# A change to a kernel

A Trainium2 kernel in raw Bass. Each change is traced through the code before it is run; then its result is given, and at the end why.

## The inputs

From the reference program:

~~~python
kernel_name = 'mk_macaron_d1_jaxref_r8_05fe4f'
~~~

The reference program's inputs, by name, type and shape:

~~~text
L0_attn_x: float32 [8, 512, 128]
L0_attn_Wq: float32 [128, 128]
L0_attn_Wk: float32 [128, 64]
L0_attn_Wv: float32 [128, 64]
L0_attn_Wo: float32 [128, 128]
L0_attn_head_scales: float32 [8]
L0_attn_head_dirs: float32 [8, 3]
L0_ffn_gate_w: float32 [16, 128]
L0_ffn_w1: float32 [16, 128, 512]
L0_ffn_w2: float32 [16, 512, 128]
~~~

## The kernel

This version passes the check below. Parts that the changes do not touch are left out, as marked.

~~~python
from contextlib import ExitStack
import numpy as np
import concourse.bass as bass
from concourse import mybir
F32 = mybir.dt.float32
BF16 = mybir.dt.bfloat16
I32 = mybir.dt.int32
ALU = mybir.AluOpType
ACT = mybir.ActivationFunctionType
X = mybir.AxisListType.X
P = 128
B, T, D = 8, 512, 128
TOKENS = B * T
TILES = TOKENS // P
TB = T // P
H, KV, HD = 8, 4, 16
G = H // KV
SINKS = 4
E, FF = 16, 512
CAP = 320
# ... lines 21 to 23 left out
FC = FF // P
ROW = D + 4
MEAN, RSTD, WEIGHT, TOKEN = D, D + 1, D + 2, D + 3
NOWHERE = 8000.0
EPS = 1e-5
SCALE = 0.25
MASKED = -1e30
# ... lines 31 to 33 left out
KR = NP * HD
MR = KV * 3
# ... lines 36 to 39 left out
    def add(name, a):
        a = np.ascontiguousarray(a, np.float32).reshape(P, -1)
        tabs[name] = a
        cols[name] = a.shape[1]
# ... lines 44 to 65 left out
    own = np.where(p[None, :] <= q[:, None], 0.0, MASKED)
# ... lines 67 to 89 left out
        self.sem, self.base, self.local, self.turn = sem, 0, 0, None
    def enter(self, turn, per):
        self.base, self.local, self.turn, self.per = self.value(), 0, turn, per
    def leave(self, turns):
        assert self.local == self.per, (self.sem, self.local, self.per)
        self.base, self.local, self.turn = self.base + turns * self.per, 0, None
# ... lines 96 to 101 left out
class Bank:
    def __init__(self):
        self.last = None
    def take(self, eng, i, sem, reads, wait=lambda eng, s, value: eng.wait_ge(s, value)):
        if self.last is not None:
            s, value, at = self.last
            v = value(at if isinstance(at, int) == isinstance(i, int) else i - 1)
            if not isinstance(v, int) or v > 0:
                wait(eng, s, v)
        self.last = (sem, reads, i)
    def drain(self, eng, i):
        s, value, at = self.last
        eng.wait_ge(s, value(at if isinstance(at, int) else i - 1))
def macaron(nc, x, Wq, Wk, Wv, Wo, head_scales, head_dirs, gate_w, w1, w2, out):
# ... lines 116 to 131 left out
    with ctx:
        def sb(name, shape, dt=F32):
            return ctx.enter_context(nc.sbuf_tensor(name, shape, dt))
        def sem(name):
            return ctx.enter_context(nc.semaphore(name))
        cft = sb("cft", [P, cf.shape[1]])
        cht = sb("cht", [P, ch.shape[1]], BF16)
        tab = {k: cft[:, a:b] for k, (a, b) in at.items()}
        tab16 = {k: cht[:, a:b] for k, (a, b) in ath.items()}
        ident, identb = tab["ident"], tab16["identb"]
# ... lines 142 to 147 left out
        gwT = sb("gwT", [P, E])
# ... lines 149 to 153 left out
        stats = sb("stats", [P, TB, 6])
        mv = [sb(f"mv{i}", [P, TB, 2]) for i in range(2)]
        veps = sb("veps", [P, TB])
        rstd = [sb(f"rstd{i}", [P, TB]) for i in range(2)]
        nbias = sb("nbias", [P, TB])
        xn = sb("xn", [P, TB, D])
        xnT = sb("xnT", [P, TB, P])
        lmax = sb("lmax", [P, TB])
        ldiff = sb("ldiff", [P, TB, E])
        lexp = sb("lexp", [P, TB, E])
        lsum = sb("lsum", [P, TB])
        cand = sb("cand", [P, TB, E])
        first = sb("first", [P, TB])
        onehot = sb("onehot", [P, TB, E], BF16)
        place = sb("place", [P, TB, E])
        base = sb("base", [P, E])
        slot = sb("slot", [P, TB])
        limit = sb("limit", [P, TB])
        valid = sb("valid", [P, TB])
        tok_now = sb("tok_now", [P, TB])
        slot_i = [sb(f"slot_i{i}", [P, TB], I32) for i in range(2)]
        pay = [sb(f"pay{i}", [P, TB, ROW]) for i in range(2)]
# ... lines 176 to 213 left out
        pskT = sb("pskT", [H * SINKS, P])
        vsink = sb("vsink", [H * SINKS, G, P])
        probs = [sb(f"probs{i}", [P, KV, 2, G, P]) for i in range(2)]
        ou = sb("ou", [P, G, P])
        rden = sb("rden", [P, G, KV])
        on = sb("on", [P, D])
        oT = sb("oT", [P, P])
        sc = [ctx.enter_context(nc.psum_tensor(f"sc{i}", [P, 2, 512], F32)) for i in range(2)]
        b4, b5, b6, b7 = (ctx.enter_context(nc.psum_tensor(f"b{i}", [P, 512], F32)) for i in (4, 5, 6, 7))
# ... lines 223 to 242 left out
        r_var = sem("r_var")
        r_rstd = sem("r_rstd")
        r_shift = sem("r_shift")
        r_xn = sem("r_xn")
        r_turned = sem("r_turned")
        r_xnT = sem("r_xnT")
        r_logits = sem("r_logits")
        r_diff = sem("r_diff")
        r_exp = sem("r_exp")
        r_onehot = sem("r_onehot")
        r_rank = sem("r_rank")
        r_based = sem("r_based")
        r_slots = sem("r_slots")
        r_payx = sem("r_payx")
        scattered = [sem("scattered0"), sem("scattered1")]
# ... lines 258 to 293 left out
        ps_turned = sem("ps_turned")
        ps_copied = sem("ps_copied")
        st_ready = sem("st_ready")
        st_exp = sem("st_exp")
        pv_ready = sem("pv_ready")
        u_copied = sem("u_copied")
        u_turned = sem("u_turned")
        o_normed = sem("o_normed")
        o_turned = sem("o_turned")
        o_copied = sem("o_copied")
        wo_ready = sem("wo_ready")
        x_added = sem("x_added")
        N_WEIGHTS = 7
        ST = TB - 1
        def wait(eng, s, value):
            if not isinstance(value, int) or value > 0:
                eng.wait_ge(s, value)
        def wait_apart(eng, s, value):
            if isinstance(value, int):
                return wait(eng, s, value)
            value = eng.to_reg(value)
            eng.wait_ge(tables_in, 48)
            eng.wait_ge(s, value)
        def has(i, n):
            return not isinstance(i, int) or 0 <= i < n
# ... lines 319 to 337 left out
            for c, per in counts:
                c.leave((hi - lo) // 2)
            for i in range(hi, stop):
                step(i, i // 2, i % 2)
# ... lines 342 to 349 stand in the diff
            half, h = HD // 2, H + KV
            two = slice(2 * u, 2 * u + 2)
            v.tensor_tensor(roped[:, two], qkv[:, two], cos4[:, two].unsqueeze(2).to_broadcast([P, 2, h, HD]), ALU.mult)
            v.tensor_tensor(rtmp[:, two, :, 0:half], qkv[:, two, :, half:], sin4[:, two, 0:half].unsqueeze(2).to_broadcast([P, 2, h, half]), ALU.mult)
            link(v.tensor_tensor(rtmp[:, two, :, half:], qkv[:, two, :, 0:half], sin4[:, two, half:].unsqueeze(2).to_broadcast([P, 2, h, half]), ALU.mult))
            v.tensor_tensor(roped[:, two], roped[:, two], rtmp[:, two], ALU.add).then_inc(a_roped, 1)
        block = ctx.enter_context(nc.Block())
        @block.sync
        def _(sp):
# ... lines 359 to 361 left out
            sp.dma_start(cht[:, :], ch_d).then_inc(tables_in, 16)
# ... lines 363 to 374 left out
            sp.dma_start(wqkv[:, 0:D], Wq).then_inc(weights_in, 16)
            sp.dma_start(wqkv[:, D:D + KV * HD], Wk).then_inc(weights_in, 16)
            sp.dma_start(wqkv[:, D + KV * HD:2 * D], Wv).then_inc(weights_in, 16)
# ... lines 378 to 416 left out
            for b in range(B):
                wait(sp, x1_in, 16 * b)
# ... lines 419 to 421 left out
            for b in range(B):
                sp.wait_ge(x_added, TB * (b + 1))
                sp.dma_start(out_b[b], xall[:, TB * b:TB * (b + 1), :]).then_inc(out_written, 16)
            experts(1)
            for u in range(2):
                sp.wait_ge(e_scattered[u], 16 * PC * PAIRS)
        @block.tensor
# ... lines 429 to 465 stand in the diff
            def experts(phase):
                g0 = PAIRS * phase
                def turn_in(p):
                    g = p + g0
                    wait(pe, e_rows, (max(g - 2, g0) if isinstance(p, int) else g - 2) * PC)
                    for c in range(PC):
                        pe.wait_ge(e_xn, g * PC + (c + 1))
                        last = turn(b4[:, P * c:P * (c + 1)] if c < 4 else b5[:, 0:P], en[:, c, :], ident)
                    last.then_inc(e_turned, 1)
                def up(p, a):
# ... lines 476 to 479 left out
                    for f in range(FC):
                        wait(pe, e_gelu, (g * 2 + a - 1) * FC + f + 1)
                        mm(hid[f], w1s[a][:, P * f:P * (f + 1)], enT[:, :, HALF * a:HALF * (a + 1)],
                           start=True, stop=True).then_inc(e_hid, 1)
                def down(p, a):
                    g = p + g0
                    pe.wait_ge(w2_in[a], (g + 1) * 16)
                    wait(pe, e_yT[a], g)
                    for f in range(FC):
                        pe.wait_ge(e_gelu, (g * 2 + a) * FC + f + 1)
                        last = mm(yps[a], w2s[a][:, f, :], hT[a][:, f, :], start=(f == 0), stop=(f == FC - 1))
                    last.then_inc(e_yps[a], 1)
                def turn_back(p):
# ... lines 493 to 499 left out
                    for c in range(PC):
                        last = turn(b4[:, P * c:P * (c + 1)] if c < 4 else b5[:, 0:P], yT[:, c, :], ident)
# ... lines 502 to 535 left out
            def a_turn(bb, b):
                bank6.take(pe, b, a_xnT, lambda b: b + 4)
                for t in range(TB):
                    pe.wait_ge(a_xn, bb * TB + (t + 1))
                    last = turn(b6[:, P * t:P * (t + 1)], an[:, t, :], ident)
                last.then_inc(a_turned, 1)
            def a_project(bb, b, half):
                pe.wait_ge(a_xnT, bb + 1)
                bank6.take(pe, b, a_qkv_copied, lambda b: (b + 2) * 2 + half + 1)
                for u in range(2):
                    last = mm(b6[:, 2 * D * u:2 * D * (u + 1)], anT[:, 2 * half + u, :], wqkv[:, :],
                              start=(u == 0), stop=(u == 1), skip_group_check=True)
                last.then_inc(a_qkv, 1)
            def turn_q(n, t, bb, b, d):
                pe.wait_ge(a_stacked, bb * 2 + (t // 2 + 1))
                bank4.take(pe, b, q_copied, lambda b: b * TB + d + 1)
                for h in range(H):
                    last = turn(b4h[0:KR, P * h:P * (h + 1)], qs[:, t, h, :], identb)
                last.then_inc(q_turned, 1)
            def turn_k(n, t, b, d):
                bank4.take(pe, b, k_copied, lambda b: b * TB + d + 1)
                for j in range(KV):
                    last = turn(b4h[0:KR, P * j:P * (j + 1)], ks[:, t, j, :], identb)
                last.then_inc(k_turned, 1)
            def scores(n, t):
                pe.wait_ge(k_copied, n + 1)
                lo = 0 if t else P
                for h in range(2):
                    wait(pe, st_exp, n * 2 + h - 3)
                    for jj in range(2):
                        j = 2 * h + jj
                        bank = sc[h][:, jj, :].rearrange("p (g k) -> p g k", g=G)
                        for g in range(G):
                            last = mm(bank[:, g, lo:2 * P], qT[0:KR, j, g, t, :],
# ... lines 570 to 572 left out
            def sink_scores(t, b):
# ... lines 574 to 577 left out
                for h in range(H):
                    last = mm(cols[:, h, :], qT[0:KR, h // G, h % G, t, :], kT[0:KR, h // G, 0, 0:SINKS],
                              start=(t > 1 and h == 0), stop=(h == H - 1), skip_group_check=True)
                last.then_inc(sink_ready, 1)
            def turned_scores(n, t, h, more):
# ... lines 583 to 585 left out
                for jj in range(2):
                    j = 2 * h + jj
                    bank = sc[h][:, jj, :].rearrange("p (b g q) -> p b g q", b=2, g=G)
# ... lines 589 to 591 left out
                    for kb in range(lo, 2):
                        last = mm(bank[:, kb], kT[:, j, t - 1 + kb, :], qT[:, j, :, t, :], start=False, stop=(kb == 1), skip_group_check=True)
                last.then_inc(st_ready, 1)
            def turn_max(n, b, d):
                pe.wait_ge(nm_split, n + 1)
                bank6.take(pe, b, nm_copied, lambda b: b * TB + d + 1)
                for g in range(G):
                    last = turn(b6h[KR:KR + MR, P * g:P * (g + 1)], nm3[:, g].rearrange("p k c -> p (k c)"), identb)
                last.then_inc(nm_turned, 1)
            def turn_sinks(t, bb, b):
                pe.wait_ge(ps_exp, bb * ST + t)
                bank6.take(pe, b, ps_copied, lambda b: b * ST + t if t < ST else b * ST)
                turn(b6[0:H * SINKS, 0:P], psk[t % 2][:, :], ident).then_inc(ps_turned, 1)
# ... lines 605 to 609 left out
            def values(n, t, h, bb):
                if h == 0:
                    pe.wait_ge(v_copied, n + 1)
                    wait(pe, u_copied, n)
                pe.wait_ge(st_exp, n * 2 + h + 1)
                first = 0 if t else 1
                for kb in range(first, 2):
                    for j in (2 * h, 2 * h + 1):
                        last = mm(b5[2 * HD * j:2 * HD * (j + 1), 0:G * P], vaug[:, t - 1 + kb, j, :],
                                  probs[t % 2][:, j, kb].rearrange("p g q -> p (g q)"),
                                  start=(kb == first), stop=(t == 0 and kb == 1), skip_group_check=True)
                if h == 1:
                    if t:
                        pe.wait_ge(ps_copied, bb * ST + t)
                        pe.wait_ge(a_vsink, bb + 1)
                        for g in range(G):
                            last = mm(b5[:, P * g:P * (g + 1)], vsink[:, g, :], pskT[:, :], start=False, stop=(g == G - 1), skip_group_check=True)
                    last.then_inc(pv_ready, 1)
            def turn_sums(n, b, d):
                pe.wait_ge(u_copied, n + 1)
                bank6.take(pe, b, o_normed, lambda b: b * TB + d + 1)
                for g in range(G):
                    last = turn(b6[:, P * g:P * (g + 1)], ou[:, g, :], ident)
                last.then_inc(u_turned, 1)
            def turn_out(n, b, d):
                pe.wait_ge(o_normed, n + 1)
                bank4.take(pe, b, o_copied, lambda b: b * TB + d + 1)
                turn(b4[:, 0:P], on[:, :], ident).then_inc(o_turned, 1)
            def project(n, b, d):
                pe.wait_ge(o_copied, n + 1)
                bank7.take(pe, b, x_added, lambda b: b * TB + d + 1)
                mm(b7[:, 0:D], oT[:, :], wo[:, :], start=True, stop=True).then_inc(wo_ready, 1)
            def step(b):
                for t in range(TB):
                    k = b * TB + t
                    c, d, e, f = k + 1, k + 2, k - 1, k - 2
                    tc, td, te = (t + 1) % TB, (t + 2) % TB, (t - 1) % TB
# ... lines 647 to 657 left out
                    if has(f, TILES):
                        turn_sums(f, b, t - 2)
                    if has(k, TILES):
                        turned_scores(k, t, 0, has(c, TILES))
                    if has(e, TILES):
                        values(e, te, 0, be)
                    if has(d, TILES):
                        turn_k(d, td, b, t + 2)
                    if has(k, TILES):
# ... lines 667 to 674 stand in the diff
                        turn_out(f, b, t - 2)
# ... lines 676 to 682 stand in the diff
                        a_project(b + 2, b, t)
                        if t == 1 and isinstance(b, int) and b == -2:
                            warm(5)
                    if t == 3 and has(b + 3, B):
# ... lines 687 to 694 stand in the diff
            bank6.drain(pe, 0)
            bank7.drain(pe, 0)
            experts(1)
        @block.scalar
        def _(act):
            act.wait_ge(gw_turned, 1)
            nc.scalar.copy(gwT[:, :], b6[:, 0:E]).then_inc(gw_copied, 1)
            def normalise(n0, dst, r, nb, done, which=range(TB)):
                for t in which:
# ... lines 704 to 718 stand in the diff
                    normalise((k + 1) * TB, xn, rstd[(u + 1) % 2], nbias, r_xn)
                    r_copy(k + 1)
                if has(k, B):
                    r_exps(k)
                    wait_apart(act, x_in[u], j * 16 + 16)
                    wait_apart(act, scattered[u], j * (16 * TB))
                    nc.scalar.copy(pay[u][:, :, 0:D], tiles(k * TB, TB)).then_inc(r_payx, 1)
            sweep2(act, route_step, -1, R_LO, R_HI, B)
            def experts(phase):
                g0 = PAIRS * phase
                nc.scalar.activation(ready[:, phase:phase + 1], tab["ident"][:, 0:1], ACT.Gelu_apprx_tanh)
                def gelus(p, a):
                    g = p + g0
                    wait(act, e_yps[a], g)
# ... lines 733 to 735 left out
                def y_copy(p, a):
                    g = p + g0
                    act.wait_ge(e_yps[a], g + 1)
                    wait(act, e_back, g)
                    nc.scalar.copy(yT[:, :, HALF * a:HALF * (a + 1)], yps[a].rearrange("p (c q) -> p c q", c=PC)).then_inc(e_yT[a], 1)
# ... lines 741 to 750 left out
            nc.scalar.activation(ready[:, 2:3], tab["ident"][:, 0:1], ACT.Exp)
# ... lines 752 to 754 left out
            def qkv_copy(bb, half):
                act.wait_ge(a_qkv, bb * 2 + half + 1)
                wait(act, a_roped, bb * 2)
                ps = b6[:, :].rearrange("p (u h d) -> p u h d", u=2, d=HD)
# ... lines 759 to 777 stand in the diff
                                       b4h[0:KR, :].rearrange("r (h q) -> r h q", h=H)).then_inc(q_copied, 1)
                    for h in range(2):
                        if has(k, TILES):
                            act.wait_ge(st_ready, k * 2 + h + 1)
                            wait(act, pv_ready, k - 1)
                            if t:
                                nc.scalar.activation(probs[t % 2][:, 2 * h:2 * h + 2].rearrange("p j b g q -> p j (b g q)"),
                                                     sc[h][:], ACT.Exp).then_inc(st_exp, 1)
                            else:
                                nc.scalar.activation(probs[0][:, 2 * h:2 * h + 2, 1].rearrange("p j g q -> p j (g q)"),
                                                     sc[h][:, :, G * P:2 * G * P], ACT.Exp).then_inc(st_exp, 1)
                        if h == 0 and t == 2 and has(b + 3, B) and has(k, TILES):
                            a_norm_wait(b + 3)
                            normalise((b + 3) * TB, an, arstd, anbias, a_xn, (0, 1))
                        if h == 0 and t == 3 and has(b - 1, B):
                            r_norm_wait(b - 1 + B)
                            normalise((b - 1) * TB, xn, rstd[0], nbias, r_xn, (0, 1))
                        if h == 0 and has(d, TILES):
# ... lines 796 to 804 stand in the diff
                        else:
                            a_norm_wait(b + 3)
                            normalise((b + 3) * TB, an, arstd, anbias, a_xn)
                    if t == 3 and has(b - 1, B):
                        normalise((b - 1) * TB, xn, rstd[0], nbias, r_xn, (2, 3))
                    if has(c, TILES):
                        act.wait_ge(nm_turned, c + 1)
                        nc.scalar.copy(qT[KR:KR + MR, :, :, tc, :].rearrange("r k g q -> r g k q"),
                                       b6h[KR:KR + MR, 0:G * P].rearrange("r (g q) -> r g q", g=G).unsqueeze(2).to_broadcast([MR, G, KV, P])).then_inc(nm_copied, 1)
                        if tc:
                            act.wait_ge(ps_diff, b * ST + tc)
                            wait(act, ps_turned, b * ST + tc - 2)
                            nc.scalar.activation(psk[tc % 2][:, :], psd[:].rearrange("p h s -> p (h s)"), ACT.Exp).then_inc(ps_exp, 1)
                    if t < 2 and has(b + 2, B):
                        qkv_copy(b + 2, t)
                    if t == 3 and has(b - 1, B):
                        r_copy(b - 1 + B)
                    if t == 3 and has(b + 3, B):
                        act.wait_ge(a_turned, b + 4)
# ... lines 824 to 834 stand in the diff
            v = nc.vector
            chain = Count(vec_chain)
            def link(ins, wait=wait):
                ins.then_inc(vec_chain, 1)
                wait(dve, vec_chain, chain.up())
            def mark(ins):
                ins.then_inc(vec_chain, 1)
                return chain.up()
            def need(value):
                wait(dve, vec_chain, value)
            dve.wait_ge(tables_in, 48)
# ... lines 846 to 902 stand in the diff
                if has(k, B):
                    r_route(k, u, j * (16 * TB), b5)
                if has(k + 2, B):
                    dve.wait_ge(x_in[u], j * 16 + 32)
                    means((k + 2) * TB, stats, mv[u], veps, r_var)
                if has(k, B):
                    r_place(k, u)
            fresh_ranks()
            sweep2(dve, route_step, -2, R_LO, R_HI, B, [(chain, 2 * ROUTE_LINKS)])
            def experts(phase):
                g0 = PAIRS * phase
                def norm(p):
                    g = p + g0
                    dve.wait_ge(rows_in, (g + 1) * 16)
                    wait(dve, e_turned, g)
                    for c in range(PC):
                        r = rows[:, bass.ds(p, 1), c, :].rearrange("p a w -> p (a w)")
                        v.tensor_scalar(en[:, c, :], r[:, 0:D], r[:, MEAN:MEAN + 1], r[:, RSTD:RSTD + 1], ALU.subtract, ALU.mult).then_inc(e_xn, 1)
                def copy_in(p):
                    g = p + g0
                    dve.wait_ge(e_turned, g + 1)
                    wait(dve, e_hid, g * (2 * FC))
                    v.tensor_copy(enT[:, 0:4, :].rearrange("p c q -> p (c q)"), b4[:, :])
                    v.tensor_copy(enT[:, 4, :], b5[:, 0:P]).then_inc(e_xT, 1)
                def add_back(p, u, before):
                    g = p + g0
                    wait(dve, e_scattered[u], before * (16 * PC))
# ... lines 930 to 975 left out
            def bend(bb):
# ... lines 977 to 985 left out
                v.tensor_tensor(rest[:], roped[:], part1[:], ALU.subtract).then_inc(a_bent, 1)
            q5 = qs[:].rearrange("p t h (s d) -> p t h s d", s=NP)
            k5 = ks[:].rearrange("p t h (s d) -> p t h s d", s=NP)
            def stack(bb, half):
# ... lines 990 to 992 left out
                wait(dve, k_turned, (bb - 1) * TB + 2 * half + 2)
# ... lines 994 to 996 left out
                for t in (2 * half, 2 * half + 1):
# ... lines 998 to 1000 left out
                    ins = v.tensor_copy(k5[:, t, :, 0:5:4, :], part2[:, t, H:].unsqueeze(2).to_broadcast([P, KV, 2, HD]))
                ins.then_inc(a_stacked, 1)
            def add(n):
                dve.wait_ge(wo_ready, n + 1)
                xf = tiles(n, 1).rearrange("p a d -> p (a d)")
                v.tensor_tensor(xf, b7[:, 0:D], xf, ALU.add).then_inc(x_added, 1)
            def output(n):
                dve.wait_ge(u_turned, n + 1)
                o5 = b6[:, 0:G * P].rearrange("p (g j u d) -> p g j u d", g=G, u=2, d=HD)
                link(v.reciprocal(rden[:], o5[:, :, :, 1, 0]))
# ... lines 1011 to 1016 stand in the diff
                    c, f = k + 1, k - 2
                    if t == 1 and has(b, B):
                        dve.wait_ge(a_vs, b + 1)
                        wait(dve, pv_ready, b * TB)
                        v.tensor_tensor(vsink[:], b7[0:H * SINKS, 0:P].unsqueeze(1).to_broadcast([H * SINKS, G, P]),
                                        tab["own_head"][0:H * SINKS, :].rearrange("p (g c) -> p g c", g=G), ALU.mult).then_inc(a_vsink, 1)
                    if t == 2 and has(b + 3, B):
                        dve.wait_ge(a_rstd, b + 4)
                        shift(amv, arstd, anbias, a_shift)
                    if has(c, TILES):
# ... lines 1027 to 1034 stand in the diff
                        if has(b - 2, B):
                            r_route(b - 2 + B, b % 2, 16 * TB * (4 + (b - 2) // 2), b7, (mv[0], rstd[0]))
                    if t == 1:
                        if has(b + 3, B):
                            dve.wait_ge(x1_in, (b + 4) * 16)
                            wait(dve, a_xn, (b + 3) * TB)
                            means((b + 3) * TB, astats, amv, aveps, a_var)
# ... lines 1042 to 1048 stand in the diff
                            dve.wait_ge(r_xn, (b - 1 + B) * TB)
                            means((b - 1) * TB, stats, mv[0], veps, r_var)
                    if t == 3:
                        if has(b - 1, B):
                            r_shift_of(b - 1 + B, 0)
                        if isinstance(b, int) and b == -2:
                            dve.wait_ge(a_qkv_copied, 2)
                            rotate(v, link, 1)
                        if has(b + 2, B):
# ... lines 1058 to 1065 stand in the diff
            gp = nc.gpsimd
            chain = Count(pool_chain)
            def link(ins):
                ins.then_inc(pool_chain, 1)
                pool.wait_ge(pool_chain, chain.up())
            gp.memset(vaug[:, :, :, HD:2 * HD], 1.0)
            pool.wait_ge(tables_in, 48)
            def rstds(g, ve, r, var, done):
                pool.wait_ge(var, g + 1)
                gp.tensor_tensor(r[:, :], ve[:, :], tab["nhalf"], ALU.pow).then_inc(done, 1)
            def scatter(g, s, phase, which=range(TB)):
                wait_apart(pool, r_slots, g + 1)
                wait_apart(pool, r_payx, g + 1)
                for t in which:
                    gp.indirect_dma_start(out=slots_d[phase], out_offset=bass.IndirectOffsetOnAxis(ap=slot_i[s][:, t:t + 1], axis=0),
                                          in_=pay[s][:, t, :], in_offset=None, bounds_check=E * CAP - 1, oob_is_err=False).then_inc(scattered[s], 16)
# ... lines 1082 to 1100 left out
            def rope(bb):
                wait(pool, a_bent, bb)
                for u in range(1 if isinstance(bb, int) and bb == 0 else 2):
                    pool.wait_ge(a_qkv_copied, bb * 2 + u + 1)
                    rotate(gp, link, u)
            def step(b):
                for t in range(TB):
                    k = b * TB + t
                    d = k + 2
                    if has(d, TILES):
                        pool.wait_ge(a_qkv_copied, (b + (t + 2) // TB) * 2 + 2)
                        wait(pool, pv_ready, k)
                        gp.tensor_copy(vaug[:, (t + 2) % TB, :, 0:HD], vall[:, bass.ds(d, 1)].rearrange("p a k d -> p (a k) d")).then_inc(v_copied, 1)
                    if t == 1 and has(b + 3, B):
# ... lines 1115 to 1132 stand in the diff
_INS = ["L0_attn_x", "L0_attn_Wq", "L0_attn_Wk", "L0_attn_Wv", "L0_attn_Wo", "L0_attn_head_scales", "L0_attn_head_dirs",
        "L0_ffn_gate_w", "L0_ffn_w1", "L0_ffn_w2"]
def kernel(**inputs):
    import numpy as _np
    import concourse.bacc as _bacc
# ... lines 1138 to 1149 left out
~~~

## The check

Each version is built for the chip and then run in the instruction-level simulator with its race detector on. The run must end, and the outputs must be finite and agree with the reference within bounds. A version can fail by a data race, a semaphore race, a deadlock, NaN or inf, wrong values, a read of memory that it has not written, or a refusal by the build. The simulator fills memory that was never written with NaN and refuses most reads of bytes that still belong to an earlier tile. The race detector takes semaphore waits and drains, with what follows from them, as order. Queue order serves between TensorE's matmuls and transposes, except in the row-tile case below; on another engine it does not order a compute instruction's write after an earlier compute instruction's read, whatever the distance. It also counts as data races, when nothing orders them, two engines on one PSUM bank and 32-partition quadrant, reads included; two matmuls from different row tiles of one tiling mode into one bank and quadrant; and two Pool instructions in which different Q7 cores both read or both write the same 16 partitions, the cores being counted from each operand's start partition. A wait on an engine's compute instruction covers its earlier compute instructions. Most reads of SBUF or PSUM bytes last written under another tensor's name are refused, padding included.

## Change 1, to the kernel above

~~~diff
--- before.py
+++ after.py
@@ -342,8 +342,10 @@
         R_LO, R_HI = 2, B - 2
         E_LO, E_HI = 1, PAIRS - 1
         E2_LO, E2_HI = 2, PAIRS - 2
-        def last_batch(b):
-            return isinstance(b, int) and b == B
+        HALVES = (range(0, TB // 2), range(TB // 2, TB))
+        LAST = 2 * B - 1
+        def scattered_of(b):
+            return scattered[b % 2], 16 * TB * (4 + b // 2)
         def tiles(n, k):
             return xall[:, bass.ds(n, k), :]
         def rotate(v, link, u):
@@ -429,37 +431,38 @@
         def _(pe):
             mm, turn = nc.tensor.matmul, nc.tensor.transpose
             bank4, bank5, bank6, bank7 = Bank(), Bank(), Bank(), Bank()
-            def warm(n):
+            def warm(n, into=sc[1][:, 1, :]):
                 for _ in range(n):
-                    mm(sc[1][:, 1, :], identb, cht[:, 0:512], start=True, stop=True)
+                    mm(into, identb, cht[:, 0:512], start=True, stop=True)
             pe.wait_ge(tables_in, 48)
             bank6.take(pe, 0, gw_copied, lambda i: 1)
             turn(b6[:, 0:E], gw[:, :], ident[0:E, 0:E]).then_inc(gw_turned, 1)
-            def r_turn(g, i, g_of):
-                bank4.take(pe, i, r_xnT, lambda i: g_of(i) + 1)
-                for t in range(TB):
-                    pe.wait_ge(r_xn, g * TB + (t + 1))
-                    last = turn(b4[:, P * t:P * (t + 1)], xn[:, t, :], ident)
+            def r_turn(g, i, g_of, bank, ps, normed, ts=range(TB)):
+                bank.take(pe, i, r_xnT, lambda i: g_of(i) + 1)
+                for t in ts:
+                    pe.wait_ge(r_xn, normed + (t + 1))
+                    last = turn(ps[:, P * t:P * (t + 1)], xn[:, t, :], ident)
                 last.then_inc(r_turned, 1)
-            def r_logit(g, i, g_of, bank, ps):
+            def r_logit(g, i, g_of, bank, ps, ts=range(TB)):
                 pe.wait_ge(r_xnT, g + 1)
                 bank.take(pe, i, r_diff, lambda i: g_of(i) + 1)
-                for t in range(TB):
-                    last = mm(ps[:, E * t:E * (t + 1)], xnT[:, t, :], gwT[:, :], start=(t == 0), stop=(t == TB - 1), skip_group_check=True)
+                for t in ts:
+                    last = mm(ps[:, E * t:E * (t + 1)], xnT[:, t, :], gwT[:, :], start=(t == ts[0]), stop=(t == ts[-1]), skip_group_check=True)
                 last.then_inc(r_logits, 1)
-            def r_ranks(g, i, g_of):
+            def r_ranks(g, i, g_of, bank, ps, ts=range(TB)):
+                n = len(ts)
                 pe.wait_ge(r_onehot, g + 1)
-                bank7.take(pe, i, r_based, lambda i: g_of(i) + 1)
-                mm(b7[:, 0:TB * E], tab16["upto"], onehot[:].rearrange("p t e -> p (t e)"), start=True, stop=False, skip_group_check=True)
-                for t in range(TB):
-                    last = mm(b7[:, E * (t + 1):E * (TB + 1)].rearrange("p (t e) -> p t e", e=E), tab16["ones"],
-                              onehot[:, t:t + 1, :].to_broadcast([P, TB - t, E]), start=False, stop=(t == TB - 1), skip_group_check=True)
+                bank.take(pe, i, r_based, lambda i: g_of(i) + 1)
+                mm(ps[:, 0:n * E], tab16["upto"], onehot[:, ts[0]:ts[0] + n].rearrange("p t e -> p (t e)"), start=True, stop=False, skip_group_check=True)
+                for t in range(n):
+                    last = mm(ps[:, E * (t + 1):E * (n + 1)].rearrange("p (t e) -> p t e", e=E), tab16["ones"],
+                              onehot[:, ts[0] + t:ts[0] + t + 1, :].to_broadcast([P, n - t, E]), start=False, stop=(t == n - 1), skip_group_check=True)
                 last.then_inc(r_rank, 1)
             def route_step(k, j, u):
                 if has(k + 1, B):
-                    r_turn(k + 1, k, lambda i: i + 1)
+                    r_turn(k + 1, k, lambda i: i + 1, bank4, b4, (k + 1) * TB)
                 if has(k, B):
-                    r_ranks(k, k, lambda i: i)
+                    r_ranks(k, k, lambda i: i, bank7, b7)
                 if has(k + 1, B):
                     r_logit(k + 1, k, lambda i: i + 1, bank5, b5)
             sweep2(pe, route_step, -1, R_LO, R_HI, B)
@@ -667,8 +670,8 @@
                         turned_scores(k, t, 1, has(c, TILES))
                     if t == 0 and has(b - 2, B):
                         r_logit(b - 2 + B, b, lambda i: i - 2 + B, bank7, b7)
-                    if t == (1 if last_batch(b) else 2) and has(b - 2, B):
-                        r_ranks(b - 2 + B, b, lambda i: i - 2 + B)
+                    if t == 2 and has(b - 2, B):
+                        r_ranks(b - 2 + B, b, lambda i: i - 2 + B, bank7, b7)
                     if has(c, TILES):
                         turn_max(c, b, t + 1)
                     if has(f, TILES):
@@ -676,7 +679,7 @@
                     if has(e, TILES):
                         values(e, te, 1, be)
                     if t == 3 and has(b - 1, B):
-                        r_turn(b - 1 + B, b, lambda i: i - 1 + B)
+                        r_turn(b - 1 + B, b, lambda i: i - 1 + B, bank4, b4, (b - 1 + B) * TB)
                     if has(f, TILES):
                         project(f, b, t - 2)
                     if t < 2 and has(b + 2, B):
@@ -687,8 +690,32 @@
                         a_turn(b + 3, b)
                         if isinstance(b, int) and b < -1:
                             warm(2 if b == -3 else 5)
-            for b in range(-3, B + 2):
+            def closing():
+                full, late = LAST - 1, (LAST, LAST + 1)
+                turn_sinks(ST, B - 1, B)
+                r_logit(full, B, lambda i: full, bank7, b7)
+                turn_sums(TILES - 2, B, -2)
+                for h in range(2):
+                    values(TILES - 1, TB - 1, h, B - 1)
+                turned, logits, ranks = sc[1][:, 0, :], sc[0][:, 0, :], sc[0][:, 1, :]
+                bank_t, bank_l, bank_r = Bank(), Bank(), Bank()
+                r_ranks(full, B, lambda i: full, bank_r, ranks)
+                turn_out(TILES - 2, B, -2)
+                r_turn(late[0], B, lambda i: late[0], bank_t, turned, LAST * TB, HALVES[0])
+                project(TILES - 2, B, -2)
+                turn_sums(TILES - 1, B, -1)
+                r_logit(late[0], B, lambda i: late[0], bank_l, logits, HALVES[0])
+                turn_out(TILES - 1, B, -1)
+                project(TILES - 1, B, -1)
+                r_ranks(late[0], B, lambda i: late[0], bank_r, ranks, HALVES[0])
+                warm(6, b5[:, :])
+                r_turn(late[1], B, lambda i: late[1], bank_t, turned, LAST * TB, HALVES[1])
+                warm(2, b5[:, :])
+                r_logit(late[1], B, lambda i: late[1], bank_l, logits, HALVES[1])
+                r_ranks(late[1], B, lambda i: late[1], bank_r, ranks, HALVES[1])
+            for b in range(-3, B):
                 step(b)
+            closing()
             pe.wait_ge(st_exp, 2 * TILES)
             pe.wait_ge(u_copied, TILES)
             bank4.drain(pe, 0)
@@ -704,15 +731,19 @@
                     nc.scalar.activation(dst[:, t, :], tiles(n0 + t, 1).rearrange("p a d -> p (a d)"), ACT.Identity,
                                          scale=r[:, t:t + 1], bias=nb[:, t:t + 1]).then_inc(done, 1)
             def r_norm_wait(g):
-                wait_apart(act, r_turned, g)
+                wait_apart(act, r_turned, min(g, LAST))
                 wait_apart(act, r_shift, g + 1)
-            def r_copy(g):
+            def r_copy(g, ps=b4, ts=range(TB)):
                 act.wait_ge(r_turned, g + 1)
-                wait(act, r_logits, g)
-                nc.scalar.copy(xnT[:].rearrange("p t c -> p (t c)"), b4[:, :]).then_inc(r_xnT, 1)
-            def r_exps(g):
+                wait(act, r_logits, min(g, LAST))
+                nc.scalar.copy(xnT[:, ts[0]:ts[-1] + 1].rearrange("p t c -> p (t c)"), ps[:, P * ts[0]:P * (ts[-1] + 1)]).then_inc(r_xnT, 1)
+            def r_exps(g, ts=range(TB)):
                 act.wait_ge(r_diff, g + 1)
-                nc.scalar.activation(lexp[:].rearrange("p t e -> p (t e)"), ldiff[:].rearrange("p t e -> p (t e)"), ACT.Exp).then_inc(r_exp, 1)
+                some = slice(ts[0], ts[-1] + 1)
+                nc.scalar.activation(lexp[:, some].rearrange("p t e -> p (t e)"), ldiff[:, some].rearrange("p t e -> p (t e)"), ACT.Exp).then_inc(r_exp, 1)
+            def r_pay(b, ts=range(TB)):
+                act.wait_ge(*scattered_of(b))
+                nc.scalar.copy(pay[b % 2][:, ts[0]:ts[-1] + 1, 0:D], tiles(b * TB + ts[0], len(ts))).then_inc(r_payx, 1)
             def route_step(k, j, u):
                 if has(k + 1, B):
                     r_norm_wait(k + 1)
@@ -759,19 +790,27 @@
                 nc.scalar.copy(qkv[:, 2 * half:2 * half + 2], ps[:, :, 0:H + KV])
                 nc.scalar.copy(vall[:, bass.ds(bb * TB + 2 * half, 2)].rearrange("p u k d -> p u (k d)"),
                                b6[:, :].rearrange("p (u c) -> p u c", u=2)[:, :, D + KV * HD:]).then_inc(a_qkv_copied, 1)
+            def sums_copy(f):
+                act.wait_ge(pv_ready, f + 1)
+                wait(act, u_turned, f)
+                nc.scalar.copy(ou[:].rearrange("p g q -> p (g q)"), b5[:, 0:G * P]).then_inc(u_copied, 1)
+            def sinks_copy(e, turned):
+                act.wait_ge(ps_turned, turned)
+                wait(act, pv_ready, e)
+                nc.scalar.copy(pskT[:, :], b6[0:H * SINKS, 0:P]).then_inc(ps_copied, 1)
+            def out_copy(f):
+                act.wait_ge(o_turned, f + 1)
+                wait(act, wo_ready, f)
+                nc.scalar.copy(oT[:, :], b4[:, 0:P]).then_inc(o_copied, 1)
             def step(b):
                 for t in range(TB):
                     k = b * TB + t
                     c, d, e, f = k + 1, k + 2, k - 1, k - 2
                     tc, td, te = (t + 1) % TB, (t + 2) % TB, (t - 1) % TB
                     if has(f, TILES):
-                        act.wait_ge(pv_ready, f + 1)
-                        wait(act, u_turned, f)
-                        nc.scalar.copy(ou[:].rearrange("p g q -> p (g q)"), b5[:, 0:G * P]).then_inc(u_copied, 1)
+                        sums_copy(f)
                     if has(e, TILES) and te:
-                        act.wait_ge(ps_turned, (b + (t - 1) // TB) * ST + te)
-                        wait(act, pv_ready, e)
-                        nc.scalar.copy(pskT[:, :], b6[0:H * SINKS, 0:P]).then_inc(ps_copied, 1)
+                        sinks_copy(e, (b + (t - 1) // TB) * ST + te)
                     if has(d, TILES):
                         act.wait_ge(q_turned, d + 1)
                         nc.scalar.copy(qT[0:KR, :, :, td, :].rearrange("r k g q -> r (k g) q"),
@@ -796,9 +835,7 @@
                             act.wait_ge(k_turned, d + 1)
                             nc.scalar.copy(kT[0:KR, :, td, :], b4h[0:KR, 0:KV * P].rearrange("r (k q) -> r k q", k=KV)).then_inc(k_copied, 1)
                     if has(f, TILES):
-                        act.wait_ge(o_turned, f + 1)
-                        wait(act, wo_ready, f)
-                        nc.scalar.copy(oT[:, :], b4[:, 0:P]).then_inc(o_copied, 1)
+                        out_copy(f)
                     if t == 2 and has(b + 3, B):
                         if has(k, TILES):
                             normalise((b + 3) * TB, an, arstd, anbias, a_xn, (2, 3))
@@ -824,11 +861,30 @@
                         wait(act, a_qkv, (b + 3) * 2)
                         nc.scalar.copy(anT[:].rearrange("p t c -> p (t c)"), b6[:, :]).then_inc(a_xnT, 1)
                     if t == 0 and has(b - 2, B):
-                        act.wait_ge(scattered[b % 2], 16 * TB * (4 + (b - 2) // 2))
-                        nc.scalar.copy(pay[b % 2][:, :, 0:D], tiles((b - 2) * TB, TB)).then_inc(r_payx, 1)
+                        r_pay(b - 2)
                         r_exps(b - 2 + B)
-            for b in range(-3, B + 2):
+            def closing():
+                turned = sc[1][:, 0, :]
+                sums_copy(TILES - 2)
+                sinks_copy(TILES - 1, B * ST)
+                r_exps(LAST - 1)
+                r_pay(B - 2)
+                r_norm_wait(LAST)
+                normalise((B - 1) * TB, xn, rstd[1], nbias, r_xn, HALVES[0])
+                out_copy(TILES - 2)
+                r_copy(LAST, turned, HALVES[0])
+                sums_copy(TILES - 1)
+                out_copy(TILES - 1)
+                r_exps(LAST, HALVES[0])
+                r_pay(B - 1, HALVES[0])
+                r_norm_wait(LAST + 1)
+                normalise((B - 1) * TB, xn, rstd[1], nbias, r_xn, HALVES[1])
+                r_copy(LAST + 1, turned, HALVES[1])
+                r_exps(LAST + 1, HALVES[1])
+                r_pay(B - 1, HALVES[1])
+            for b in range(-3, B):
                 step(b)
+            closing()
             experts(1)
         @block.vector
         def _(dve):
@@ -846,57 +902,61 @@
             def fresh_ranks():
                 v.tensor_copy(base[:, :], tab["base"])
                 link(v.tensor_copy(tok_now[:, :], tab["token"]))
-            def means(n0, st, m, ve, done):
-                for t in range(TB):
+            def means(n0, st, m, ve, done, ts=range(TB)):
+                some = slice(ts[0], ts[-1] + 1)
+                for t in ts:
                     ins = v.bn_stats(st[:, t, :], tiles(n0 + t, 1).rearrange("p a d -> p (a d)"))
                 link(ins, wait_apart)
-                for t in range(TB):
+                for t in ts:
                     ins = v.bn_aggr(m[:, t, :], st[:, t, :])
                 link(ins)
-                v.tensor_scalar(ve[:, :], m[:, :, 1], EPS, None, ALU.add).then_inc(done, 1)
-            def shift(m, r, nb, done):
-                v.scalar_tensor_tensor(nb[:, :], m[:, :, 0], -1.0, r[:, :], ALU.mult, ALU.mult).then_inc(done, 1)
-            def r_shift_of(g, s):
+                v.tensor_scalar(ve[:, some], m[:, some, 1], EPS, None, ALU.add).then_inc(done, 1)
+            def shift(m, r, nb, done, ts=range(TB)):
+                some = slice(ts[0], ts[-1] + 1)
+                v.scalar_tensor_tensor(nb[:, some], m[:, some, 0], -1.0, r[:, some], ALU.mult, ALU.mult).then_inc(done, 1)
+            def r_shift_of(g, s, ts=range(TB)):
                 dve.wait_ge(r_rstd, g + 1)
-                wait(dve, r_xn, g * TB)
-                shift(mv[s], rstd[s], nbias, r_shift)
-            def r_route(g, s, before, ps, norm=None):
+                wait(dve, r_xn, min(g, LAST) * TB)
+                shift(mv[s], rstd[s], nbias, r_shift, ts)
+            def r_route(g, s, before, ps, norm=None, ts=range(TB)):
                 m, r = (mv[s], rstd[s]) if norm is None else norm
-                logits = ps[:, 0:TB * E].rearrange("p (t e) -> p t e", e=E)
+                n_ts, some = len(ts), slice(ts[0], ts[-1] + 1)
+                logits = ps[:, ts[0] * E:(ts[-1] + 1) * E].rearrange("p (t e) -> p t e", e=E)
                 dve.wait_ge(r_logits, g + 1)
-                largest = mark(v.tensor_reduce(lmax[:, :], logits, X, ALU.max))
+                largest = mark(v.tensor_reduce(lmax[:, some], logits, X, ALU.max))
                 need(largest)
-                v.tensor_tensor(ldiff[:], logits, lmax[:, :].unsqueeze(2).to_broadcast([P, TB, E]), ALU.subtract).then_inc(r_diff, 1)
+                v.tensor_tensor(ldiff[:, some], logits, lmax[:, some].unsqueeze(2).to_broadcast([P, n_ts, E]), ALU.subtract).then_inc(r_diff, 1)
                 dve.wait_ge(r_diff, g + 1)
-                candidates = mark(v.scalar_tensor_tensor(cand[:], ldiff[:], 0.0, tab["descend"].unsqueeze(1).to_broadcast([P, TB, E]), ALU.is_equal, ALU.mult))
+                candidates = mark(v.scalar_tensor_tensor(cand[:, some], ldiff[:, some], 0.0, tab["descend"].unsqueeze(1).to_broadcast([P, n_ts, E]), ALU.is_equal, ALU.mult))
                 need(candidates)
-                chosen = mark(v.tensor_reduce(first[:, :], cand[:], X, ALU.max))
+                chosen = mark(v.tensor_reduce(first[:, some], cand[:, some], X, ALU.max))
                 need(chosen)
-                v.tensor_tensor(onehot[:], cand[:], first[:, :].unsqueeze(2).to_broadcast([P, TB, E]), ALU.is_equal).then_inc(r_onehot, 1)
+                v.tensor_tensor(onehot[:, some], cand[:, some], first[:, some].unsqueeze(2).to_broadcast([P, n_ts, E]), ALU.is_equal).then_inc(r_onehot, 1)
                 wait(dve, scattered[s], before)
-                v.tensor_copy(pay[s][:, :, MEAN], m[:, :, 0])
-                v.tensor_copy(pay[s][:, :, RSTD], r[:, :])
-                v.tensor_copy(pay[s][:, :, TOKEN], tok_now[:, :])
-                v.tensor_scalar(tok_now[:, :], tok_now[:, :], float(T), None, ALU.add)
-            def r_place(g, s):
+                v.tensor_copy(pay[s][:, some, MEAN], m[:, some, 0])
+                v.tensor_copy(pay[s][:, some, RSTD], r[:, some])
+                v.tensor_copy(pay[s][:, some, TOKEN], tok_now[:, some])
+                v.tensor_scalar(tok_now[:, some], tok_now[:, some], float(T), None, ALU.add)
+            def r_place(g, s, ps=b7, ts=range(TB)):
+                n_ts, some = len(ts), slice(ts[0], ts[-1] + 1)
                 dve.wait_ge(r_exp, g + 1)
-                mark(v.tensor_reduce(lsum[:, :], lexp[:], X, ALU.add))
+                mark(v.tensor_reduce(lsum[:, some], lexp[:, some], X, ALU.add))
                 dve.wait_ge(r_rank, g + 1)
-                placed = mark(v.tensor_tensor(place[:], b7[:, 0:TB * E].rearrange("p (t e) -> p t e", e=E),
-                                              base[:, :].unsqueeze(1).to_broadcast([P, TB, E]), ALU.add))
-                v.tensor_scalar(limit[:, :], first[:, :], -float(CAP), float((E + 1) * CAP), ALU.mult, ALU.add)
+                placed = mark(v.tensor_tensor(place[:, some], ps[:, 0:n_ts * E].rearrange("p (t e) -> p t e", e=E),
+                                              base[:, :].unsqueeze(1).to_broadcast([P, n_ts, E]), ALU.add))
+                v.tensor_scalar(limit[:, some], first[:, some], -float(CAP), float((E + 1) * CAP), ALU.mult, ALU.add)
                 need(placed)
-                own = mark(v.tensor_tensor(place[:], place[:], onehot[:], ALU.mult))
-                v.tensor_tensor(base[:, :], b7[:, TB * E:(TB + 1) * E], base[:, :], ALU.add).then_inc(r_based, 1)
-                doubled = mark(v.tensor_scalar(lsum[:, :], lsum[:, :], 2.0, None, ALU.mult))
+                own = mark(v.tensor_tensor(place[:, some], place[:, some], onehot[:, some], ALU.mult))
+                v.tensor_tensor(base[:, :], ps[:, n_ts * E:(n_ts + 1) * E], base[:, :], ALU.add).then_inc(r_based, 1)
+                doubled = mark(v.tensor_scalar(lsum[:, some], lsum[:, some], 2.0, None, ALU.mult))
                 need(own)
-                slotted = mark(v.tensor_reduce(slot[:, :], place[:], X, ALU.add))
+                slotted = mark(v.tensor_reduce(slot[:, some], place[:, some], X, ALU.add))
                 need(doubled)
-                v.reciprocal(pay[s][:, :, WEIGHT], lsum[:, :])
+                v.reciprocal(pay[s][:, some, WEIGHT], lsum[:, some])
                 need(slotted)
-                link(v.tensor_tensor(valid[:, :], slot[:, :], limit[:, :], ALU.is_lt))
-                link(v.scalar_tensor_tensor(slot[:, :], slot[:, :], NOWHERE, valid[:, :], ALU.subtract, ALU.mult))
-                v.tensor_scalar(slot_i[s][:, :], slot[:, :], NOWHERE, None, ALU.add).then_inc(r_slots, 1)
+                link(v.tensor_tensor(valid[:, some], slot[:, some], limit[:, some], ALU.is_lt))
+                link(v.scalar_tensor_tensor(slot[:, some], slot[:, some], NOWHERE, valid[:, some], ALU.subtract, ALU.mult))
+                v.tensor_scalar(slot_i[s][:, some], slot[:, some], NOWHERE, None, ALU.add).then_inc(r_slots, 1)
             def route_step(k, j, u):
                 if has(k + 1, B):
                     r_shift_of(k + 1, (u + 1) % 2)
@@ -1011,6 +1071,10 @@
                 wait(dve, o_turned, n)
                 v.tensor_tensor(on[:, :].rearrange("p (j g d) -> p g j d", g=G, d=HD), o5[:, :, :, 0],
                                 rden[:].unsqueeze(3).to_broadcast([P, G, KV, HD]), ALU.mult).then_inc(o_normed, 1)
+            def r_means_half(h):
+                dve.wait_ge(x_added, (B - 1) * TB + HALVES[h][-1] + 1)
+                dve.wait_ge(r_xn, LAST * TB)
+                means((B - 1) * TB, stats, mv[1], veps, r_var, HALVES[h])
             def step(b):
                 for t in range(TB):
                     k = b * TB + t
@@ -1027,8 +1091,6 @@
                         maxima(c, (t + 1) % TB, b)
                     if has(f, TILES):
                         output(f)
-                    if t == 1 and last_batch(b):
-                        r_place(b - 2 + B, b % 2)
                     if t == 0:
                         if has(b + 1, B):
                             stack(b + 1, 0)
@@ -1042,7 +1104,7 @@
                         if has(b + 1, B):
                             stack(b + 1, 1)
                     if t == 2:
-                        if has(b - 2, B) and not last_batch(b):
+                        if has(b - 2, B):
                             r_place(b - 2 + B, b % 2)
                         if has(b - 1, B):
                             dve.wait_ge(x_added, b * TB)
@@ -1058,8 +1120,26 @@
                             bend(b + 2)
                     if has(f, TILES):
                         add(f)
-            for b in range(-3, B + 2):
+                if b == B - 1:
+                    r_means_half(0)
+            def closing():
+                logits, ranks = sc[0][:, 0, :], sc[0][:, 1, :]
+                r_route(LAST - 1, (B - 2) % 2, scattered_of(B - 2)[1], b7, (mv[0], rstd[0]))
+                r_shift_of(LAST, 1, HALVES[0])
+                output(TILES - 2)
+                r_place(LAST - 1, (B - 2) % 2, ranks)
+                add(TILES - 2)
+                output(TILES - 1)
+                r_route(LAST, (B - 1) % 2, scattered_of(B - 1)[1], logits, (mv[1], rstd[1]), ts=HALVES[0])
+                add(TILES - 1)
+                r_means_half(1)
+                r_place(LAST, (B - 1) % 2, ranks, HALVES[0])
+                r_shift_of(LAST + 1, 1, HALVES[1])
+                r_route(LAST + 1, (B - 1) % 2, scattered_of(B - 1)[1], logits, (mv[1], rstd[1]), ts=HALVES[1])
+                r_place(LAST + 1, (B - 1) % 2, ranks, HALVES[1])
+            for b in range(-3, B):
                 step(b)
+            closing()
             experts(1)
         @block.gpsimd
         def _(pool):
@@ -1115,18 +1195,28 @@
                         rstds(b + 3, aveps, arstd, a_var, a_rstd)
                     if t == 1 and has(b + 2, B):
                         rope(b + 2)
-                    if t < 3 and 0 <= b - 3 < B - 2:
+                    if t < 3 and 0 <= b - 3:
                         scatter(b - 3 + B, (b - 1) % 2, 1, (t + 1,))
-                    if t == 2 and last_batch(b):
-                        scatter(b - 2 + B, 0, 1, (0,))
                     if t == 2 and has(b - 1, B):
                         rstds(b - 1 + B, veps, rstd[0], r_var, r_rstd)
                     if t == 3 and isinstance(b, int) and b == 1:
                         pool.wait_ge(fresh_out[1], 16 * PAIRS)
                     if t == 3 and has(b - 2, B):
-                        scatter(b - 2 + B, b % 2, 1, (0,) if b < B else (1, 2, 3) if last_batch(b) else range(TB))
-            for b in range(-3, B + 2):
+                        scatter(b - 2 + B, b % 2, 1, (0,) if b < B - 1 else range(TB))
+            def rstds_of_half(h):
+                ts = HALVES[h]
+                pool.wait_ge(r_var, LAST + h + 1)
+                gp.tensor_tensor(rstd[1][:, ts[0]:ts[-1] + 1], veps[:, ts[0]:ts[-1] + 1], tab["nhalf"][:, ts[0]:ts[-1] + 1], ALU.pow).then_inc(r_rstd, 1)
+            def closing():
+                rstds_of_half(0)
+                scatter(LAST - 1, (B - 2) % 2, 1, (0, 1, 2))
+                rstds_of_half(1)
+                scatter(LAST - 1, (B - 2) % 2, 1, (3,))
+                for h in range(2):
+                    scatter(LAST + h, (B - 1) % 2, 1, HALVES[h])
+            for b in range(-3, B):
                 step(b)
+            closing()
             pool.wait_ge(out_written, 16 * B)
             experts(1)
 ROUTE_LINKS = 12
~~~

### Trace

1. Hunks in order.
   - Helpers: `last_batch` goes; `HALVES` = (0,1),(2,3), `LAST` = 15 and `scattered_of` arrive.
   - TensorE: `r_turn`, `r_logit` and `r_ranks` take bank, PSUM and tile range. Steps run b = -3..7, then `closing()` uses sc[1][:,0] (turned), sc[0][:,0] (logits), sc[0][:,1] (ranks), and `warm` writes b5.
   - ScalarE: `min(g, LAST)` in `r_norm_wait` and `r_copy`; half ranges for xn, xnT, lexp and pay; copies become helpers; `closing()`.
   - VectorE: half ranges, `min(g, LAST) * TB` in `r_shift_of`, `r_means_half`, `closing()`.
   - Pool: scatter schedule, half rstds, `closing()`.

2. Counts before closing. Router groups 0..7 belong to the first sweep, and 8..14 come from b-1+B for b = 1..7. So r_var, r_rstd, r_shift, r_turned and r_xnT stand at 15, and r_xn at 60. r_logits, r_diff, r_onehot, r_exp, r_rank, r_based, r_slots and r_payx stand at 14.

3. Statistics of group 15. `r_means_half(0)` sits after the t loop of b = 7 and waits x_added >= 28+1+1 = 30. `add(29)` is issued at b = 7, t = 3, so that count is reached. It waits r_xn >= 60, which orders the earlier reads of rstd and veps. r_var becomes 16, and Pool waits LAST+0+1 = 16. The second half waits x_added >= 32, after `add(31)`, and gives r_var 17. Halves of stats, mv[1], veps and rstd[1] are disjoint. The counts agree.

4. Normalise and turn. ScalarE waits r_turned >= 15 and r_shift >= 16, writes xn[0:2], and r_xn reaches 62. TensorE waits 60+1 and 60+2. The second half uses r_shift >= 17 and r_turned >= min(16,15) = 15, then r_xn 63 and 64. `bank_t` makes the second turn wait r_xnT >= 16, produced by the first `r_copy`.

5. New PSUM users. Is sc free although its `Bank` objects are fresh? Before any closing write there, `values(31, 3, 1, 7)` waits st_exp >= 31*2+2 = 64, covering ScalarE's last sc read. Second logits wait r_diff >= 16; ranks wait r_based >= 15, then 16. Ranks occupy (n+1)*16 columns: 80 or 48. `warm(6, b5)` follows `turn_sums(31)`, which waits u_copied >= 32, so b5 has been read. Bank conflicts close with those waits.

6. The b7 hand-over: `r_logit(14)` takes it after x_added >= 30. `project(30)` waits r_diff >= 15, after VectorE's second read of the logits. `project(31)` waits x_added >= 31.

7. Expert handover. Could phase 1 write sc while `r_place(16)` reads ranks? TensorE waits e_xn, incremented by VectorE's `norm` after `r_place(16)`; a wait on an engine's compute instruction covers its earlier compute instructions. That closes for the printed expert path.

8. Scatters. At b = 7 Pool sends group 12 tiles 1..3, then all of group 13. scattered[0] is 256+3*64 = 448 and scattered[1] is also 448. `scattered_of(6)` and `scattered_of(7)` both ask 448. Group 14 waits r_slots and r_payx >= 15; the halves wait 16 and 17. The second-half wait of 448 is already met by what the first half observed, and it writes other columns of pay[1] and slot_i[1]. Each scattered count ends at 512.

9. Ordering cycle in closing? TensorE: turn_sinks, logit 14, sums 30, values 31, ranks 14, turn_out 30, turn 15, project 30, sums 31. ScalarE: sums 30, sinks, exp 14, pay, normalise 15, out_copy 30, r_copy 15, sums 31. VectorE: route 14, shift 15, output 30, place 14, add 30, output 31, route 15, add 31. Each waited item is issued before its waiter's own later items: u_copied 32 needs r_xnT's copy, whose turn precedes `turn_sums(31)`. No cycle with integer arguments.

10. Half buffers: onehot[0:2] is rewritten after `r_place(14)` waited r_rank >= 15. ldiff is rewritten after r_exp >= 15, and lexp after r_diff >= 16. The mark and link count in `route_step` is unchanged, so 2*ROUTE_LINKS holds.

11. Now the first sweep. The changed `r_norm_wait`, `r_copy` and `r_shift_of` are also called from `route_step(k, j, u)` under `sweep2(..., R_LO, R_HI, B)`, with R_LO = 2 and R_HI = 6. Is k an integer there? `c.leave((hi - lo) // 2)` multiplies the chain by a trip count, `has` tests `not isinstance(i, int)`, and `wait_apart` calls `eng.to_reg(value)`. So k is a run-time expression for groups 2..5. The loop opening itself is left out.

12. What does `min(g, LAST)` do with such a g? Python's `min` evaluates `LAST < g` and takes its truth value while the kernel is being traced. A comparison of a run-time value can be a condition for an `If`, not a Python bool. The passing code avoids exactly this: `max(g - 2, g0) if isinstance(p, int) else g - 2`. The new `min` calls have no such guard, and no printed line redefines `min`.

13. Consequence. If the condition object is simply truthy, `min` returns 15. In the loop's first trip ScalarE then waits r_turned >= 15 while about 3 turns exist, and VectorE waits r_xn >= 15*4 = 60 while 12 exist. TensorE waits r_xn for its next turn, so nobody advances. If the object refuses truth or comparison, tracing stops at the build instead. Only a falsy result would keep g and let the version run. Which one applies is not printed.

14. Weighing: the closing schedule holds in counts, banks and order; its riskiest access, ranks into sc[0][:,1], is closed by st_exp >= 64. The exposed place is the unguarded `min` over a loop expression, reached long before closing. The forecast is waits fixed at final values inside the first sweep, hence a hang, with a build stop as the nearest alternative and a pass possible if the expression survives `min`.

Verdict before the run: it deadlocks (chance of passing: 42 in 100).

### Result

The version passed the check. It also gave the right result on a Trainium2 chip.

## Why change 1 passed

A near version failed with a data race:

~~~text
RaceCondition: Single-core race (core 0)
READ(rstd0) without proper synchronization with prior op WRITE(rstd0) which is Pool instruction #218, but this READ is only synchronized with Pool instructions through #213.
Prior Instruction I-9075 :  PL TensorTensor wait:S[r_var]>=16 out=[dt.float32@rstd0_set:[[4, 128], [1, 2]]] in=[dt.float32@veps_set:[[4, 128], [1, 2]], dt.float32@cft_set+292:[[584, 128], [1, 2]]] op=AluOpType.pow  update:S[r_rstd]++1
Current Instruction I-7867 : DVE TensorCopy out=[dt.float32@pay0_set+129:[[528, 128], [132, 4]]] in=[dt.float32@rstd0_set:[[4, 128], [1, 4]]] 
~~~

From that version to this one:

~~~diff
--- before.py
+++ after.py
@@ -871,5 +871,5 @@
                 r_pay(B - 2)
                 r_norm_wait(LAST)
-                normalise((B - 1) * TB, xn, rstd[0], nbias, r_xn, HALVES[0])
+                normalise((B - 1) * TB, xn, rstd[1], nbias, r_xn, HALVES[0])
                 out_copy(TILES - 2)
                 r_copy(LAST, turned, HALVES[0])
@@ -879,5 +879,5 @@
                 r_pay(B - 1, HALVES[0])
                 r_norm_wait(LAST + 1)
-                normalise((B - 1) * TB, xn, rstd[0], nbias, r_xn, HALVES[1])
+                normalise((B - 1) * TB, xn, rstd[1], nbias, r_xn, HALVES[1])
                 r_copy(LAST + 1, turned, HALVES[1])
                 r_exps(LAST + 1, HALVES[1])
@@ -1075,5 +1075,5 @@
                 dve.wait_ge(x_added, (B - 1) * TB + HALVES[h][-1] + 1)
                 dve.wait_ge(r_xn, LAST * TB)
-                means((B - 1) * TB, stats, mv[0], veps, r_var, HALVES[h])
+                means((B - 1) * TB, stats, mv[1], veps, r_var, HALVES[h])
             def step(b):
                 for t in range(TB):
@@ -1126,15 +1126,15 @@
                 logits, ranks = sc[0][:, 0, :], sc[0][:, 1, :]
                 r_route(LAST - 1, (B - 2) % 2, scattered_of(B - 2)[1], b7, (mv[0], rstd[0]))
-                r_shift_of(LAST, 0, HALVES[0])
+                r_shift_of(LAST, 1, HALVES[0])
                 output(TILES - 2)
                 r_place(LAST - 1, (B - 2) % 2, ranks)
                 add(TILES - 2)
                 output(TILES - 1)
-                r_route(LAST, (B - 1) % 2, scattered_of(B - 1)[1], logits, (mv[0], rstd[0]), ts=HALVES[0])
+                r_route(LAST, (B - 1) % 2, scattered_of(B - 1)[1], logits, (mv[1], rstd[1]), ts=HALVES[0])
                 add(TILES - 1)
                 r_means_half(1)
                 r_place(LAST, (B - 1) % 2, ranks, HALVES[0])
-                r_shift_of(LAST + 1, 0, HALVES[1])
-                r_route(LAST + 1, (B - 1) % 2, scattered_of(B - 1)[1], logits, (mv[0], rstd[0]), ts=HALVES[1])
+                r_shift_of(LAST + 1, 1, HALVES[1])
+                r_route(LAST + 1, (B - 1) % 2, scattered_of(B - 1)[1], logits, (mv[1], rstd[1]), ts=HALVES[1])
                 r_place(LAST + 1, (B - 1) % 2, ranks, HALVES[1])
             for b in range(-3, B):
@@ -1207,5 +1207,5 @@
                 ts = HALVES[h]
                 pool.wait_ge(r_var, LAST + h + 1)
-                gp.tensor_tensor(rstd[0][:, ts[0]:ts[-1] + 1], veps[:, ts[0]:ts[-1] + 1], tab["nhalf"][:, ts[0]:ts[-1] + 1], ALU.pow).then_inc(r_rstd, 1)
+                gp.tensor_tensor(rstd[1][:, ts[0]:ts[-1] + 1], veps[:, ts[0]:ts[-1] + 1], tab["nhalf"][:, ts[0]:ts[-1] + 1], ALU.pow).then_inc(r_rstd, 1)
             def closing():
                 rstds_of_half(0)
~~~

The tight place is the overlap of group 14 and the first half of group 15. VectorE issues `r_means_half(0)` at the end of `step(7)`, before the closing `r_route(LAST - 1, ..., (mv[0], rstd[0]))`. Its `r_var` reaches 16, and Pool's `rstds_of_half(0)` waits only for that. Pool may therefore write while group 14's statistics are still unread.

This version writes `mv[1]` and `rstd[1]`, last used by group 7. VectorE's reads of them precede the increment to 16, and its `r_xn >= LAST * TB` = 60 covers ScalarE's. The two halves use separate columns.

The near version used index 0. Its message names that pair: Pool's `pow` into two columns of `rstd0`, waiting `r_var>=16`, against VectorE's copy of four columns into `pay0` from offset 129, which is `RSTD`. VectorE was synchronised with Pool only through #213, not #218. Its `r_rstd >= 16` stands in `r_shift_of`, after that copy, and even a wait placed before it would have delivered overwritten values. By program order `means` into `mv[0]` would also have replaced two group-14 means before they were copied; no message shows this.

The deciding rule, that a write and a read by different engines need an order, comes from the message. The Trainium skill's overview page agrees, calling unsynced concurrent access a real hazard.

The trace in hindsight. Steps 12 and 13 went wrong, and step 14 and the verdict rest on them; step 11, that `k` is a run-time expression inside the sweep, stands. They took `wait_apart(act, r_turned, min(g, LAST))` over a loop expression as probably choosing 15 or stopping the build. Step 13 itself allowed a third case, in which `g` is kept, and said that nothing printed chooses; the forecast still went to the hang. The run rules out both the hang and the refusal. How the expression compares is not printed, so the mechanism stays unknown; the printed code supported only doubt.

Step 3 is incomplete. It says that `r_xn >= 60` "orders the earlier reads of rstd and veps". That wait covers ScalarE's `normalise`, not the later `r_route(14)` read of `rstd[0]`. What closes the case is the index 1, which the step mentions but never tests. Comparing `(mv[0], rstd[0])` in the closing `r_route` with `mv[1]` in `r_means_half` would have shown it. The recounted semaphore values of steps 2 to 8 hold.

To carry over. When a change starts the next group's statistics before the previous group's payload copies, check that the two groups use different buffers, since the wait for new statistics does not protect the old ones. Do not rest a hang on how an expression compares when that behaviour is not printed.
